# A change to a kernel

A Trainium2 kernel in raw Bass. Each change is traced through the code before it is run; then its result is given, and at the end why.

## The inputs

From the reference program:

~~~python
kernel_name = 'mk_recurrent_d2_jaxref_r8_4d415b'
~~~

The reference program's inputs, by name, type and shape:

~~~text
L0_attn_x: float32 [4, 512, 128]
L0_attn_global_token: float32 [1, 1, 128]
L0_attn_qkv_w: float32 [384, 128]
L0_attn_proj_w: float32 [128, 128]
L0_attn_proj_b: float32 [128]
L0_ffn_router_weight: float32 [8, 128]
L0_ffn_router_bias: float32 [8]
L0_ffn_gate_up_proj: float32 [8, 128, 512]
L0_ffn_gate_up_bias: float32 [8, 512]
L0_ffn_down_proj: float32 [8, 256, 128]
L0_ffn_down_bias: float32 [8, 128]
L1_attn_w_qkv: float32 [3072, 128]
L1_attn_w_out: float32 [128, 1024]
L1_attn_rel_bias: float32 [255, 16]
L1_ffn_router_W: float32 [128, 15]
L1_ffn_router_b: float32 [15]
L1_ffn_sW1: float32 [128, 128]
L1_ffn_sb1: float32 [128]
L1_ffn_sW2: float32 [128, 128]
L1_ffn_sb2: float32 [128]
L1_ffn_eW1: float32 [15, 128, 128]
L1_ffn_eb1: float32 [15, 128]
L1_ffn_eW2: float32 [15, 128, 128]
L1_ffn_eb2: float32 [15, 128]
~~~

## The kernel

This version passes the check below. Parts that the changes do not touch are left out, as marked.

~~~python
from contextlib import ExitStack
import concourse.bass as bass
from concourse import mybir
P = 128
F32 = mybir.dt.float32
F16 = mybir.dt.float16
BF16 = mybir.dt.bfloat16
ALU = mybir.AluOpType
ACT = mybir.ActivationFunctionType
AXX = mybir.AxisListType.X
B, S, C = 4, 512, 128
TPB = S // P
NT = B * TPB
H = 16
D0, D1 = C // H, 64
NH = B * H
G = 4
NG = NH // G
BLK = 64
NBLK = S // BLK + 1
KPAD = 5 * P
E0, TOP0, I0 = 8, 2, 256
E1, TOP1 = 15, 3
NE1 = E1 + 1
ALPHA, LIMIT, EPS = 1.702, 7.0, 1e-5
BIG = -1.0e30
FIRST = [1, 128, 256, 384, 512]
WIDTH = [513 - f for f in FIRST]
BASE = [0, WIDTH[0], WIDTH[0] + WIDTH[1], sum(WIDTH[:3]), sum(WIDTH[:4])]
PW = sum(WIDTH)
QT = [(1, 127), (128, 128), (256, 128), (384, 128), (512, 1)]
class Mem:
    def __init__(self, nc, ctx):
        self.nc, self.ctx = nc, ctx
    def sb(self, name, shape, dt=F32):
        return self.ctx.enter_context(self.nc.sbuf_tensor(name, shape, dt))
    def ps(self, name, shape, dt=F32):
        return self.ctx.enter_context(self.nc.psum_tensor(name, shape, dt))
    def sem(self, name):
        return self.ctx.enter_context(self.nc.semaphore(name))
def own_chain(eng, sem):
    count = [0]
    def link(ins):
        count[0] += 1
        ins.then_inc(sem, 1)
        eng.wait_ge(sem, count[0])
    return link
def three_passes(nc, out, wh, wl, xh, xl):
    nc.tensor.matmul(out, wh, xl, start=True, stop=False)
    nc.tensor.matmul(out, wl, xh, start=False, stop=False)
    return nc.tensor.matmul(out, wh, xh, start=False, stop=True)
def layer_norm_phase(nc, tag, x, xh, xl, ident, glob, loads=None, fills=None):
    with ExitStack() as ctx:
# ... lines 54 to 65 left out
        block = ctx.enter_context(nc.Block())
        if loads is not None:
            block.sync(loads)
        if fills is not None:
            block.gpsimd(fills)
        @block.vector
        def _(dve):
# ... lines 73 to 85 left out
            for b in range(B):
                dve.wait_ge(hi_ready, b + 1)
                nc.vector.tensor_tensor(xl[:, b, 1:1 + S], xt[:, b, :], xh[:, b, 1:1 + S],
                                        ALU.subtract)
            if glob is not None:
                for b in range(B):
                    ins = nc.vector.tensor_copy(xh[:, b, 0:1], glob[:])
# ... lines 93 to 96 left out
        def _(act):
            act.wait_ge(var_ready, 1)
            nc.scalar.activation(rstd[:], rstd[:], ACT.Sqrt).then_inc(std_ready, 1)
            for b in range(B):
                act.wait_ge(xt_ready, b + 1)
                nc.scalar.activation(xh[:, b, 1:1 + S], xt[:, b, :], ACT.Copy).then_inc(hi_ready, 1)
        @block.tensor
        def _(pe):
            for t in range(NT):
                pe.wait_ge(xn_ready, t + 1)
                ins = nc.tensor.transpose(xt[:, t // TPB, (t % TPB) * P:(t % TPB + 1) * P],
                                          xn[:, t, :], ident[:])
                if t % TPB == TPB - 1:
                    ins.then_inc(xt_ready, 1)
def project0_phase(nc, k, xh, xl, w, q4, kz, v0):
    with ExitStack() as ctx:
# ... lines 113 to 142 left out
        def own_head(eng, b, g, j):
            out, own = kz[:, b * 16 + (4 * g + j), 0:S], k["own"][:, j:j + 1]
            if eng is nc.scalar:
                return eng.activation(out, k4[:, g % 2, :], ACT.Copy, scale=own)
            if eng is nc.gpsimd:
                return eng.tensor_tensor(out, k4[:, g % 2, :], own.to_broadcast([P, S]), ALU.mult)
            return eng.tensor_scalar(out, k4[:, g % 2, :], own, None, ALU.mult)
        @block.gpsimd
        def _(pool):
            pool.sem_inc(pool_spread, 2)
            with pool.Fori(0, B) as b:
                for g in range(4):
                    pool.wait_ge(k4_ready, b * 4 + (g + 1))
                    own_head(nc.gpsimd, b, g, 3).then_inc(pool_spread, 1)
# ... lines 157 to 204 left out
        def _(act):
            act.preload_act_table(ACT.Exp)
            act.sem_inc(act_spread, 2)
            def spread(b, g):
                act.wait_ge(k4_ready, b * 4 + (g + 1))
                act.sem_inc(passed, 1)
                own_head(nc.scalar, b, g, 2).then_inc(act_spread, 1)
            with act.Fori(0, B) as b:
                for u in range(8):
                    act.wait_ge(acc_ready, b * 8 + (u + 1))
                    act.wait_ge(acc_free, b * 8 + (u + 3))
                    nc.scalar.activation(signed[:, u % 2, :], acc[:, u % 4, :], ACT.Copy,
                                         scale=k["sign_q"] if u % 2 == 0 else k["sign_k"]
                                         ).then_inc(signed_ready, 1)
                    if u % 2 == 1 and u > 1:
                        spread(b, u // 2 - 1)
                spread(b, 3)
# ... lines 222 to 257 left out
def by_groups(eng, count, slot, per=4):
    for c in range(per):
        slot(0, c, c == 0, False)
    with eng.Fori(1, count - 1) as k:
        for c in range(per):
            slot(k, c, False, False)
    for c in range(per):
        slot(count - 1, c, False, c == per - 1)
def shift(k, c, by, per=4):
    return k + (c + by) // per, (c + by) % per
def attention0_phase(nc, k, q4, kz, v0, z0, loads):
    scale = float(D0) ** -0.5
    with ExitStack() as ctx:
# ... lines 271 to 297 left out
        def _(pe):
            def scores(kk, c, u):
                n = kk * 4 + c
                pe.wait_ge(smax_free, n * 2 + (u + 1))
                for i in (2 * u, 2 * u + 1):
                    w = 5 * BLK if u == 0 else S
                    ins = nc.tensor.matmul(smax[:, u, i % 2, 0:w], q4[:, kk, i * P:(i + 1) * P],
                                           kz[:, n, 0:w], start=True, stop=True)
                if u == 0:
                    ins = nc.tensor.matmul(smax[:, 0, 0, 5 * BLK:5 * BLK + 1],
                                           q4[:, kk, 3 * P:4 * P], kz[:, n, S:S + 1],
                                           start=True, stop=True)
                ins.then_inc(smax_ready, 1)
            def transposed(kk, c, u):
                n = kk * 4 + c
                pe.wait_ge(st_free, n * 3 + (u + 1))
                for ch in ((0,), (1,), (2, 3, 4))[u]:
                    col = BASE[ch] - BASE[2] if u == 2 else 0
                    first = FIRST[ch]
                    keys = slice(ch * P, (ch + 1) * P)
                    nc.tensor.matmul(st[:, u, col:col + WIDTH[ch]], kz[:, n, keys],
                                     q4[:, kk, first - 1:S], start=True, stop=False)
                    if ch < 4:
                        w = P * ch + BLK - first
                        nc.tensor.matmul(st[:, u, col:col + w], k["mask_keys"][:, 0, :],
                                         k["mask_cols"][:, 0:w], start=False, stop=False)
                    else:
                        nc.tensor.matmul(st[:, u, col:col + 1], k["mask_keys"][:, 1, :],
                                         k["mask_cols"][:, 0:1], start=False, stop=False)
                    for i in range(max(ch - 1, 0), TPB):
                        lo = max(first - 1, i * P)
                        at = col + lo - (first - 1)
                        w = (i + 1) * P - lo
                        ins = nc.tensor.matmul(st[:, u, at:at + w],
                                               mx[:, c % 2, i:i + 1].to_broadcast([P, P]),
                                               k["neg_id16"][:, P - w:P],
                                               start=False, stop=i == TPB - 1)
                ins.then_inc(st_ready, 1)
            def weighted(kk, c):
                n = kk * 4 + c
                pe.wait_ge(hi_ready, n + 1)
                pe.wait_ge(lo_ready, n + 3)
                if c % 2 == 0:
                    pe.wait_ge(o_free, kk * 2 + (c // 2 + 1))
                for qi, (q0, cnt) in enumerate(QT):
                    ob = o[0:cnt, c % 2, qi, :]
                    for ch in range(qi + 1):
                        a = BASE[ch] + q0 - FIRST[ch]
                        nc.tensor.matmul(ob, ph[:, c, a:a + cnt], v0[:, n, ch, :],
                                         start=ch == 0, stop=False)
                        ins = nc.tensor.matmul(ob[:, 0:D0 + 1], pl[:, c, a:a + cnt],
                                               v0[:, n, ch, 0:D0 + 1], start=False,
                                               stop=ch == qi)
                ins.then_inc(pv_done, 1)
# ... lines 352 to 354 left out
            scores(0, 0, 1)
            def slot(kk, c, first, final):
                if not final:
                    scores(*shift(kk, c, 1), 0)
                    scores(*shift(kk, c, 1), 1)
                pe.wait_ge(mx_ready, kk * 4 + (c + 1))
                for u in range(3):
                    transposed(kk, c, u)
                if not (isinstance(kk, int) and kk == 0 and c < 2):
                    weighted(*shift(kk, c, -2))
            by_groups(pe, NG, slot)
            weighted(NG - 1, 2)
            weighted(NG - 1, 3)
        @block.vector
        def _(dve):
# ... lines 370 to 389 left out
            def normalise(kk, c):
                n = kk * 4 + c
                dve.wait_ge(pv_done, n + 5)
                nc.vector.reciprocal(r[:, c // 2], o[:, :, :, D0]).then_inc(r_ready, 1)
                dve.wait_ge(r_ready, kk * 2 + (c // 2 + 1))
                nc.vector.tensor_tensor(
                    zu[:, c // 2], o[:], r[:, c // 2].unsqueeze(3).to_broadcast(
                        [P, 2, 5, 2 * D0 + 1]), ALU.mult).then_inc(o_free, 1)
                dve.wait_ge(o_free, kk * 2 + (c // 2 + 2))
                parts = zu[:, c // 2].rearrange("p h t d -> p t h d")
                nc.vector.tensor_tensor(z0[:, :, bass.ds(kk * 4 + (c - 1), 2), :],
                                        parts[:, :, :, 0:D0], parts[:, :, :, D0 + 1:], ALU.add)
            maxima(0, 0)
            def slot(kk, c, first, final):
                if c % 2 == 0 and not (isinstance(kk, int) and kk == 0):
                    normalise(*shift(kk, c, -3))
                if not final:
                    maxima(*shift(kk, c, 1))
            by_groups(dve, NG, slot)
            normalise(NG - 1, 1)
            normalise(NG - 1, 3)
        @block.scalar
        def _(act):
            act.sem_inc(st_free, 3)
            act.preload_act_table(ACT.Exp)
            def slot(kk, c, first, final):
                n = kk * 4 + c
                act.wait_ge(lo_ready, n + 1)
                act.wait_ge(pv_done, n + 1)
                for u in range(3):
                    a, w = BASE[u], (PW - BASE[2] if u == 2 else WIDTH[u])
                    act.wait_ge(st_ready, n * 3 + (u + 1))
                    nc.scalar.activation(p32[:, c % 2, a:a + w], st[:, u, 0:w],
                                         ACT.Exp, scale=scale).then_inc(st_free, 1)
                act.wait_ge(st_free, n * 3 + 6)
                nc.scalar.activation(ph[:, c, :], p32[:, c % 2, :], ACT.Copy
                                     ).then_inc(hi_ready, 1)
            by_groups(act, NG, slot)
        @block.gpsimd
        def _(pool):
            pool.sem_inc(lo_ready, 2)
            def slot(kk, c, first, final):
                n = kk * 4 + c
                pool.wait_ge(hi_ready, n + 1)
                pool.wait_ge(pv_done, n + 1)
                nc.gpsimd.tensor_tensor(pl[:, c, :], p32[:, c % 2, :], ph[:, c, :],
                                        ALU.subtract).then_inc(lo_ready, 1)
            by_groups(pool, NG, slot)
# ... lines 438 to 446 left out
        def turn(b):
            for qi, (q0, cnt) in enumerate(QT):
                ins = nc.tensor.transpose(zt[:, b % 2, q0 - 1:q0 - 1 + cnt],
                                          z0[0:cnt, qi, b * H:(b + 1) * H, :],
                                          k["id"][0:cnt, 0:cnt])
            ins.then_inc(zt_ready, 1)
# ... lines 453 to 463 left out
    def out_read(pe):
        pe.wait_ge(s_ready, B)
    def scalar(act):
        for b in range(B):
            act.wait_ge(zt_ready, b + 1)
            if b >= 2:
                act.wait_ge(out_ready, b - 1)
            nc.scalar.activation(zts[:, b % 2, :], zt[:, b % 2, :], ACT.Copy
                                 ).then_inc(zts_ready, 1)
    def vector(dve):
        for b in range(B):
            dve.wait_ge(out_ready, b + 1)
            nc.vector.tensor_tensor(
                s[:, b * TPB:(b + 1) * TPB, :], out[:, b, :].rearrange("p (t c) -> p t c", t=TPB),
                w["proj0_b"][:].unsqueeze(1).to_broadcast([P, TPB, C]), ALU.add
                ).then_inc(s_ready, 1)
# ... lines 480 to 545 left out
        def _(act):
            act.wait_ge(shifted, 1)
            nc.scalar.activation(e[:], e[:], ACT.Exp).then_inc(exp_ready, 1)
            job["scalar"](act)
            for b in range(B):
                act.wait_ge(ct_ready, b + 1)
                nc.scalar.activation(cts[:, b, :], ct[0:n_all, b % 2, :], ACT.Copy
                                     ).then_inc(cts_ready, 1)
# ... lines 554 to 563 left out
            def turn(b):
                for i in range(TPB):
                    ins = nc.tensor.transpose(ct[0:n_all, b % 2, i * P:(i + 1) * P],
                                              cw[:, b * TPB + i, :], k["id"][:])
                ins.then_inc(ct_ready, 1)
# ... lines 569 to 582 left out
def experts0_phase(nc, k, xh, xl, w, cw, acc):
    U = 2 * B
    with ExitStack() as ctx:
# ... lines 586 to 609 left out
        def before(e, u, by, per=U):
            ge, gu_ = shift(e, u, -by, per)
            return None if isinstance(ge, int) and ge < 0 else (ge, gu_)
        @block.gpsimd
        def _(pool):
            pool.sem_inc(gs_ready, 4)
            def slot(e, u, first, final):
                pool.wait_ge(sig_ready, e * U + (u + 1))
                nc.gpsimd.tensor_tensor(sig[:, u % 4, :], gate[:, u % 4, :], sig[:, u % 4, :],
                                        ALU.mult).then_inc(gs_ready, 1)
            by_groups(pool, E0, slot, U)
        @block.scalar
        def _(act):
# ... lines 623 to 626 left out
            def sigmoid(e, u):
                act.wait_ge(gate_ready, e * U + (u + 1))
                act.wait_ge(hid_ready, e * U + (u + 5))
                nc.scalar.activation(sig[:, u % 4, :], gate[:, u % 4, :], ACT.Sigmoid,
                                     scale=ALPHA).then_inc(sig_ready, 1)
            def slot(e, u, first, final):
                n1 = e * U + (u + 1)
                act.wait_ge(gate_made, n1)
                act.wait_ge(gs_ready, n1)
                act.sem_inc(passed, 1)
                nc.scalar.activation(gate[:, u % 4, :], gu[:, u % 2, 0, :], ACT.Identity,
                                     bias=w["gu_b"][:, e, u % 2:u % 2 + 1]
                                     ).then_inc(gate_biased, 1)
                if not first:
                    sigmoid(*before(e, u, 1))
                act.wait_ge(up_made, n1)
# ... lines 643 to 649 left out
        def _(dve):
# ... lines 651 to 656 left out
            def product(e, u):
                dve.wait_ge(up_ready, e * U + (u + 1))
                dve.wait_ge(gs_ready, e * U + (u + 5))
                dve.wait_ge(out_ready, e * (U // 2) + (u // 2 + 1))
                nc.vector.tensor_tensor(hid[:, u % 4, :], up[:, u, :], sig[:, u % 4, :],
                                        ALU.mult).then_inc(hid_ready, 1)
            def accumulate(e, b):
                g = e * B + b
                dve.wait_ge(out_ready, g + 3)
                dve.wait_ge(out_free, g + 1)
                for i in range(TPB):
                    t = b * TPB + i
                    ins = nc.vector.scalar_tensor_tensor(
                        acc[:, t, :], out[:, b % 4, i * C:(i + 1) * C], cw[:, t, bass.ds(e, 1)],
                        acc[:, t, :], ALU.mult, ALU.add)
                ins.then_inc(out_free, 1)
            def slot(e, u, first, final):
                dve.wait_ge(gate_biased, e * U + (u + 3))
                nc.vector.tensor_scalar(gate[:, u % 4, :], gate[:, u % 4, :], LIMIT, None, ALU.min
                                        ).then_inc(gate_ready, 1)
                if before(e, u, 2):
                    product(*before(e, u, 2))
                dve.wait_ge(up_biased, e * U + (u + 3))
                nc.vector.tensor_scalar(up[:, u, :], up[:, u, :], LIMIT + 1.0, 1.0 - LIMIT,
                                        ALU.min, ALU.max).then_inc(up_ready, 1)
                if u % 2 == 0 and before(e, u // 2, 3, B):
                    accumulate(*before(e, u // 2, 3, B))
            by_groups(dve, E0, slot, U)
# ... lines 685 to 689 left out
        def _(pe):
            pe.sem_inc(out_ready, 2)
            pe.wait_ge(w_ready, 2)
            def down(e, b):
                pe.wait_ge(hid_ready, e * U + (2 * b + 10))
                pe.wait_ge(out_free, e * B + (b + 1))
                for i in range(TPB):
                    for half in range(2):
                        ins = nc.tensor.matmul(out[:, b % 4, i * C:(i + 1) * C],
                                               hid[:, (2 * b + half) % 4, i * P:(i + 1) * P],
                                               w["down"][:, e, half, :],
                                               start=half == 0, stop=half == 1)
                ins.then_inc(out_ready, 1)
            def slot(e, u, first, final):
                b, half = u // 2, u % 2
                pe.wait_ge(gate_biased, e * U + (u + 1))
                pe.wait_ge(up_biased, e * U + (u + 1))
                for s, made in ((0, gate_made), (1, up_made)):
                    rows = slice(s * I0 + half * P, s * I0 + (half + 1) * P)
                    three_passes(nc, gu[:, u % 2, s, :], wh[:, e, rows], wl[:, e, rows],
                                 xh[:, b, 1:1 + S], xl[:, b, 1:1 + S]).then_inc(made, 1)
                if half == 1 and before(e, b, 2, B):
                    down(*before(e, b, 2, B))
            by_groups(pe, E0, slot, U)
            down(E0 - 1, B - 2)
            down(E0 - 1, B - 1)
def experts1_phase(nc, k, xh, xl, w, cw, acc):
    with ExitStack() as ctx:
# ... lines 718 to 735 left out
        def before(e, b, by):
            pe_, pb = shift(e, b, -by)
            return None if isinstance(pe_, int) and pe_ < 0 else (pe_, pb)
        @block.scalar
        def _(act):
            act.sem_inc(hid_ready, 4)
            act.preload_act_table(ACT.Relu)
            def slot(e, b, first, final):
                n = e * B + b
                act.wait_ge(a_ready, n + 1)
                act.wait_ge(lo_ready, n + 1)
                act.wait_ge(out_ready, n + 1)
                act.sem_inc(passed, 1)
                for to in (hid, hh):
                    ins = nc.scalar.activation(to[:, b, :], a[:, b, :], ACT.Relu,
                                               bias=w["e1_b"][:, bass.ds(e, 1)])
                ins.then_inc(hid_ready, 1)
            by_groups(act, NE1, slot)
        @block.vector
        def _(dve):
# ... lines 756 to 764 left out
            def accumulate(e, b):
                n = e * B + b
                dve.wait_ge(out_ready, n + 5)
                dve.wait_ge(out_free, n + 1)
                for i in range(TPB):
                    t = b * TPB + i
                    ins = nc.vector.scalar_tensor_tensor(
                        acc[:, t, :], out[:, b, i * C:(i + 1) * C], cw[:, t, bass.ds(e, 1)],
                        acc[:, t, :], ALU.mult, ALU.add)
                ins.then_inc(out_free, 1)
            by_groups(dve, NE1, lambda e, b, first, final: accumulate(e, b))
        @block.gpsimd
        def _(pool):
            pool.sem_inc(lo_ready, 4)
            def slot(e, b, first, final):
                n = e * B + b
                pool.wait_ge(hid_ready, n + 5)
                pool.wait_ge(out_ready, n + 1)
                nc.gpsimd.tensor_tensor(hl[:, b, :], hid[:, b, :], hh[:, b, :], ALU.subtract
                                        ).then_inc(lo_ready, 1)
            by_groups(pool, NE1, slot)
        @block.tensor
        def _(pe):
            pe.sem_inc(out_ready, 4)
            pe.wait_ge(w_ready, 2)
            def down(e, b):
                n = e * B + b
                pe.wait_ge(lo_ready, n + 5)
                pe.wait_ge(out_free, n + 1)
                for i in range(TPB):
                    part = slice(i * P, (i + 1) * P)
                    ins = three_passes(nc, out[:, b, part], hh[:, b, part], hl[:, b, part],
                                       w2h[:, e, :], w2l[:, e, :])
                ins.then_inc(out_ready, 1)
            def slot(e, b, first, final):
                pe.wait_ge(hid_ready, e * B + (b + 1))
                three_passes(nc, a[:, b, :], w1h[:, e, :], w1l[:, e, :],
                             xh[:, b, 1:1 + S], xl[:, b, 1:1 + S]).then_inc(a_ready, 1)
                if before(e, b, 3):
                    if isinstance(e, int) and e == 0:
                        pe.wait_ge(w_ready, 4)
                    down(*before(e, b, 3))
            by_groups(pe, NE1, slot)
            for b in range(1, B):
                down(NE1 - 1, b)
def update_phase(nc, tag, x, s, acc, out_dram=None):
    with ExitStack() as ctx:
        m = Mem(nc, ctx)
        sig = m.sb(f"{tag}_sig", [P, NT, C])
        sig_ready = m.sem(f"{tag}_sig_ready")
        prod_ready = m.sem(f"{tag}_prod_ready")
        gated = m.sem(f"{tag}_gated")
        x_ready = m.sem(f"{tag}_x_ready")
        stored = m.sem(f"{tag}_stored")
        block = ctx.enter_context(nc.Block())
        part = lambda t, b: t[:, b * TPB:(b + 1) * TPB, :]
        @block.scalar
        def _(act):
            for b in range(B):
                nc.scalar.activation(part(sig, b), part(acc, b), ACT.Sigmoid
                                     ).then_inc(sig_ready, 1)
        @block.gpsimd
        def _(pool):
            for b in range(B):
                nc.gpsimd.tensor_tensor(part(s, b), part(s, b), part(acc, b), ALU.mult
                                        ).then_inc(prod_ready, 1)
        @block.vector
        def _(dve):
            for b in range(B):
                dve.wait_ge(sig_ready, b + 1)
                dve.wait_ge(prod_ready, b + 1)
                nc.vector.tensor_tensor(part(s, b), part(s, b), part(sig, b), ALU.mult
                                        ).then_inc(gated, 1)
                dve.wait_ge(gated, b + 1)
                nc.vector.tensor_tensor(part(x, b), part(x, b), part(s, b), ALU.add
                                        ).then_inc(x_ready, 1)
        if out_dram is not None:
            @block.sync
            def _(sp):
                for b in range(B):
                    sp.wait_ge(x_ready, b + 1)
                    sp.dma_start(out_dram[b].rearrange("(t p) c -> p t c", p=P), part(x, b)
                                 ).then_inc(stored, 16)
                sp.wait_ge(stored, 16 * B)
def prepare1_phase(nc, k, rb_scratch, rb, han, wqk, wv, w):
    with ExitStack() as ctx:
        m = Mem(nc, ctx)
        tab = m.sb("r1_tab", [H, 2, 3 * P])
        parts = m.sb("r1_parts", [H, 3, 3 * P], F16)
        chain = m.sem("r1_chain")
        parts_ready = m.sem("r1_parts_ready")
        saved = m.sem("r1_saved")
        loaded = m.sem("r1_loaded")
        block = ctx.enter_context(nc.Block())
        @block.vector
        def _(dve):
            link = own_chain(dve, chain)
            link(nc.vector.memset(tab[:], 0.0))
            nc.vector.tensor_scalar(tab[:, 0, P:P + 255], rb[:, 0, :], rb[:, 0, 0:1], None,
                                    ALU.subtract)
            link(nc.vector.tensor_scalar(tab[:, 1, 0:255], rb[:, 1, :], rb[:, 0, 0:1], None,
                                         ALU.subtract))
            nc.vector.tensor_copy(parts[:, 0, :], tab[:, 0, :])
            link(nc.vector.tensor_copy(parts[:, 2, :], tab[:, 1, :]))
            nc.vector.tensor_tensor(parts[:, 1, :], tab[:, 0, :], parts[:, 0, :], ALU.subtract
                                    ).then_inc(parts_ready, 1)
            nc.vector.tensor_copy(wqk[:, 0], w["qk1"][:])
            link(nc.vector.tensor_copy(wv[:, 0, :], w["v1"][:]))
            nc.vector.tensor_tensor(wqk[:, 1], w["qk1"][:], wqk[:, 0], ALU.subtract)
            nc.vector.tensor_tensor(wv[:, 1, :], w["v1"][:], wv[:, 0, :], ALU.subtract)
        @block.sync
        def _(sp):
            sp.wait_ge(parts_ready, 1)
            sp.dma_start(rb_scratch.rearrange("a h n -> h a n"), parts[:]).then_inc(saved, 16)
            sp.wait_ge(saved, 16)
            for a in range(3):
                src = bass.AP(rb_scratch.tensor, a * H * 3 * P, [[1, P], [3 * P, H], [1, 2 * P]])
                sp.dma_start(han[:, a], src).then_inc(loaded, 16)
            sp.wait_ge(loaded, 48)
def attention1_phase(nc, k, xh, xl, wqk, wv, han, z1, loads):
    DV = D1 + 1
    Q, K = slice(0, D1), slice(D1, P)
    scale = float(D1) ** -0.5
    with ExitStack() as ctx:
        m = Mem(nc, ctx)
        smax = m.ps("a1_smax", [P, 2, S])
        st = m.ps("a1_st", [P, 3, S])
        o = m.ps("a1_o", [P, S])
        qk = m.ps("a1_qk", [P, S])
        vp = m.ps("a1_vp", [P, S])
        q1 = m.sb("a1_q1", [P, 4, S], F16)
        k1 = m.sb("a1_k1", [P, 4, S], F16)
        q2 = m.sb("a1_q2", [P, 4, S], F16)
        k2 = m.sb("a1_k2", [P, 4, S], F16)
        v1 = m.sb("a1_v1", [P, 4, TPB, 2 * D1 + 1], F16)
        mx = m.sb("a1_mx", [P, 2, TPB], F16)
        p32 = m.sb("a1_p32", [P, 2, TPB, S])
        ph = m.sb("a1_ph", [P, 2, TPB, S], F16)
        pl = m.sb("a1_pl", [P, 2, TPB, S], F16)
        r = m.sb("a1_r", [P, TPB])
        qk_made = m.sem("a1_qk_made")
        q_high = m.sem("a1_q_high")
        k_high = m.sem("a1_k_high")
        qk_split = m.sem("a1_qk_split")
        v_made = m.sem("a1_v_made")
        v_high = m.sem("a1_v_high")
        v_split = m.sem("a1_v_split")
        smax_ready = m.sem("a1_smax_ready")
        smax_free = m.sem("a1_smax_free")
        st_ready = m.sem("a1_st_ready")
        st_free = m.sem("a1_st_free")
        hi_ready = m.sem("a1_hi_ready")
        lo_ready = m.sem("a1_lo_ready")
        pv_done = m.sem("a1_pv_done")
        r_ready = m.sem("a1_r_ready")
        o_free = m.sem("a1_o_free")
        preset = m.sem("a1_preset")
        block = ctx.enter_context(nc.Block())
        block.sync(loads)
        UNITS = TPB + 1
        def bank(b, i):
            return (UNITS * b + i) % 2
        @block.tensor
        def _(pe):
            def project_qk(h, b):
                pe.wait_ge(qk_split, h * B + (b + 1))
                three_passes(nc, qk[:], wqk[:, 0, h, :], wqk[:, 1, h, :],
                             xh[:, b, 1:1 + S], xl[:, b, 1:1 + S]).then_inc(qk_made, 1)
            def project_v(h, b):
                pe.wait_ge(v_split, h * B + (b + 1))
                cols = bass.ds(h * D1, D1)
                for t in range(TPB):
                    a = 1 + t * P
                    ins = three_passes(nc, vp[:, t * D1:(t + 1) * D1], xh[:, b, a:a + P],
                                       xl[:, b, a:a + P], wv[:, 0, cols], wv[:, 1, cols])
                ins.then_inc(v_made, 1)
            def scores(h, b, i):
                n = h * B + b
                if i == 0:
                    pe.wait_ge(qk_split, n + 2)
                pe.wait_ge(smax_free, n * UNITS + (i + 1))
                ins = nc.tensor.matmul(smax[:, bank(b, i), :], q1[:, b, i * P:(i + 1) * P],
                                       k1[:, b, :], start=True, stop=i < 2)
                if i >= 2:
                    ins = nc.tensor.matmul(smax[:, bank(b, i), 0:(i - 1) * P], k["anti16"],
                                           han[:, 2, h, (3 - i) * P:2 * P],
                                           start=False, stop=True)
                ins.then_inc(smax_ready, 1)
            def row_of_maxima(h, b):
                n = h * B + b
                pe.wait_ge(smax_free, n * UNITS + 6)
                for i in range(TPB):
                    ins = nc.tensor.matmul(smax[0:1, bank(b, TPB), i * P:(i + 1) * P],
                                           mx[:, b % 2, i:i + 1], k["neg_id16"],
                                           start=True, stop=True)
                ins.then_inc(smax_ready, 1)
            def transposed(h, b, ch):
                n = h * B + b
                if ch == 0:
                    pe.wait_ge(smax_free, n * UNITS + 7)
                pe.wait_ge(st_free, n * TPB + (4, 2, 3, 5)[ch])
                ob = st[:, ch % 3, :]
                keys = slice(ch * P, (ch + 1) * P)
                nc.tensor.matmul(ob, k2[:, b, keys], q2[:, b, :], start=True, stop=False)
                ins = nc.tensor.matmul(ob, k1[:, b, keys], q1[:, b, :], start=False,
                                       stop=ch >= 2)
                for part in range(2 if ch < 2 else 0):
                    ins = nc.tensor.matmul(ob[:, (2 + ch) * P:S], k["anti16"],
                                           han[:, part, h, 0:(2 - ch) * P], start=False,
                                           stop=part == 1)
                ins.then_inc(st_ready, 1)
            def weighted(h, b, u):
                n = h * B + b
                if u == 0:
                    pe.wait_ge(v_split, n + 2)
                    pe.wait_ge(o_free, n + 1)
                    pe.wait_ge(lo_ready, n * 2 + 6)
                for i in (2 * u, 2 * u + 1):
                    ob = o[:, i * DV:(i + 1) * DV]
                    for ch in range(TPB):
                        cols = slice(i * P, (i + 1) * P)
                        nc.tensor.matmul(ob, pl[:, b % 2, ch, cols], v1[:, b, ch, 0:DV],
                                         start=ch == 0, stop=False)
                        nc.tensor.matmul(ob[:, 0:D1], ph[:, b % 2, ch, cols],
                                         v1[:, b, ch, DV:], start=False, stop=False)
                        ins = nc.tensor.matmul(ob, ph[:, b % 2, ch, cols], v1[:, b, ch, 0:DV],
                                               start=False, stop=ch == TPB - 1)
                if u == 1:
                    ins.then_inc(pv_done, 1)
            pe.sem_inc(pv_done, 2)
            pe.wait_ge(preset, 2)
            for b in range(2):
                project_qk(0, b)
                project_v(0, b)
            for i in range(TPB):
                scores(0, 0, i)
            row_of_maxima(0, 0)
            def slot(h, b, first, final):
                ahead = None if isinstance(h, int) and h == H - 1 and b >= 2 else shift(h, b, 2)
                for i in range(TPB):
                    if not final:
                        scores(*shift(h, b, 1), i)
                    transposed(h, b, i)
                    if i == 0 and ahead:
                        project_qk(*ahead)
                    if i == 1 and ahead:
                        project_v(*ahead)
                    if i >= 2 and not first:
                        weighted(*shift(h, b, -1), i - 2)
                if not final:
                    row_of_maxima(*shift(h, b, 1))
            by_groups(pe, H, slot)
            weighted(H - 1, B - 1, 0)
            weighted(H - 1, B - 1, 1)
        @block.vector
        def _(dve):
            dve.sem_inc(qk_split, 1)
            dve.sem_inc(v_split, 1)
            dve.sem_inc(smax_free, 2)
            dve.sem_inc(o_free, 1)
            nc.vector.memset(k2[Q], 0.0)
            nc.vector.memset(q2[Q], 0.0).then_inc(preset, 1)
            dve.wait_ge(preset, 1)
            nc.vector.memset(k2[0:1], 1.0)
            nc.vector.memset(v1[:, :, :, D1:DV], 1.0).then_inc(preset, 1)
            def low_q(h, b):
                dve.wait_ge(q_high, h * B + (b + 1))
                nc.vector.tensor_copy(q2[K, b, :], q1[Q, b, :])
                nc.vector.scalar_tensor_tensor(q1[K, b, :], qk[Q], scale, q1[Q, b, :],
                                               ALU.mult, ALU.subtract)
            def low_k(h, b):
                dve.wait_ge(k_high, h * B + (b + 1))
                nc.vector.tensor_copy(k1[Q, b, :], k1[K, b, :])
                nc.vector.tensor_tensor(k2[K, b, :], qk[K], k1[K, b, :], ALU.subtract
                                        ).then_inc(qk_split, 1)
            def low_v(h, b):
                dve.wait_ge(v_high, h * B + (b + 1))
                nc.vector.tensor_tensor(
                    v1[:, b, :, DV:], vp[:, 0:TPB * D1].rearrange("p (t d) -> p t d", t=TPB),
                    v1[:, b, :, 0:D1], ALU.subtract).then_inc(v_split, 1)
            def maximum(h, b, i):
                dve.wait_ge(smax_ready, (h * B + b) * UNITS + (i + 1))
                nc.vector.reduce_max(mx[:, b % 2, i:i + 1], smax[:, bank(b, i), :], AXX
                                     ).then_inc(smax_free, 1)
            def keep_row(h, b):
                dve.wait_ge(smax_ready, (h * B + b) * UNITS + UNITS)
                nc.vector.tensor_copy(q2[0:1, b, :], smax[0:1, bank(b, TPB), :]
                                      ).then_inc(smax_free, 1)
            def normalise(h, b):
                n = h * B + b
                dve.wait_ge(pv_done, n + 3)
                ob = o[:, 0:TPB * DV].rearrange("p (t d) -> p t d", t=TPB)
                nc.vector.reciprocal(r[:], ob[:, :, D1]).then_inc(r_ready, 1)
                dve.wait_ge(r_ready, n + 1)
                nc.vector.tensor_tensor(z1[:, b * TPB:(b + 1) * TPB, bass.ds(h * D1, D1)],
                                        ob[:, :, 0:D1],
                                        r[:].unsqueeze(2).to_broadcast([P, TPB, D1]), ALU.mult
                                        ).then_inc(o_free, 1)
            dve.wait_ge(preset, 2)
            low_q(0, 0)
            low_k(0, 0)
            low_v(0, 0)
            low_q(0, 1)
            low_k(0, 1)
            for i in range(TPB):
                maximum(0, 0, i)
            keep_row(0, 0)
            def slot(h, b, first, final):
                ahead = None if isinstance(h, int) and h == H - 1 and b >= 2 else shift(h, b, 2)
                if not final:
                    maximum(*shift(h, b, 1), 0)
                    low_v(*shift(h, b, 1))
                    maximum(*shift(h, b, 1), 1)
                if ahead:
                    low_q(*ahead)
                if not final:
                    maximum(*shift(h, b, 1), 2)
                if ahead:
                    low_k(*ahead)
                if not final:
                    maximum(*shift(h, b, 1), 3)
                if not first:
                    normalise(*shift(h, b, -1))
                if not final:
                    keep_row(*shift(h, b, 1))
            by_groups(dve, H, slot)
            normalise(H - 1, B - 1)
        @block.scalar
        def _(act):
            act.sem_inc(st_free, 4)
            act.preload_act_table(ACT.Exp)
            act.wait_ge(preset, 2)
            def high_q(h, b):
                act.wait_ge(qk_made, h * B + (b + 1))
                nc.scalar.activation(q1[Q, b, :], qk[Q], ACT.Copy, scale=scale
                                     ).then_inc(q_high, 1)
            def high_k(h, b):
                act.wait_ge(qk_made, h * B + (b + 1))
                nc.scalar.activation(k1[K, b, :], qk[K], ACT.Copy).then_inc(k_high, 1)
            def high_v(h, b):
                act.wait_ge(v_made, h * B + (b + 1))
                nc.scalar.activation(
                    v1[:, b, :, 0:D1], vp[:, 0:TPB * D1].rearrange("p (t d) -> p t d", t=TPB),
                    ACT.Copy).then_inc(v_high, 1)
            def exponent(h, b, ch):
                n = h * B + b
                act.wait_ge(st_ready, n * TPB + (ch + 1))
                act.wait_ge(lo_ready, n * 2 + (ch // 2 + 1))
                nc.scalar.activation(p32[:, b % 2, ch, :], st[:, ch % 3, :], ACT.Exp
                                     ).then_inc(st_free, 1)
            def high_p(h, b, u):
                n = h * B + b
                act.wait_ge(st_free, n * TPB + (2 * u + 6))
                act.wait_ge(pv_done, n + 1)
                nc.scalar.activation(ph[:, b % 2, 2 * u:2 * u + 2, :],
                                     p32[:, b % 2, 2 * u:2 * u + 2, :], ACT.Copy
                                     ).then_inc(hi_ready, 1)
            high_q(0, 0)
            high_k(0, 0)
            high_v(0, 0)
            high_q(0, 1)
            high_k(0, 1)
            def slot(h, b, first, final):
                ahead = None if isinstance(h, int) and h == H - 1 and b >= 2 else shift(h, b, 2)
                exponent(h, b, 0)
                if not final:
                    high_v(*shift(h, b, 1))
                if ahead:
                    high_q(*ahead)
                exponent(h, b, 1)
                if ahead:
                    high_k(*ahead)
                exponent(h, b, 2)
                high_p(h, b, 0)
                exponent(h, b, 3)
                high_p(h, b, 1)
            by_groups(act, H, slot)
        @block.gpsimd
        def _(pool):
            pool.sem_inc(lo_ready, 4)
            def slot(h, b, first, final):
                n = h * B + b
                for u in range(2):
                    half = slice(2 * u, 2 * u + 2)
                    pool.wait_ge(hi_ready, n * 2 + (u + 1))
                    pool.wait_ge(pv_done, n + 1)
                    nc.gpsimd.tensor_tensor(pl[:, b % 2, half, :], p32[:, b % 2, half, :],
                                            ph[:, b % 2, half, :], ALU.subtract
                                            ).then_inc(lo_ready, 1)
            by_groups(pool, H, slot)
def out1_job(nc, m, k, z1, w, s):
    NK = H * D1 // P
    zt = m.ps("o1_zt", [P, 4, S])
    out = m.ps("o1_out", [P, 2, S])
    zts = m.sb("o1_zts", [P, 2, NK, P])
    zt_ready = m.sem("o1_zt_ready")
    zts_ready = m.sem("o1_zts_ready")
    out_ready = m.sem("o1_out_ready")
    s_ready = m.sem("o1_s_ready")
    def turned(t):
        return zt[:, t % 2 * 2:t % 2 * 2 + 2, :].rearrange("p a (c n) -> p (a c) n", n=P)
    def tensor(pe):
        def turn(t):
            if t >= 2:
                pe.wait_ge(zts_ready, t - 1)
            for c in range(NK):
                ins = nc.tensor.transpose(turned(t)[:, c, :], z1[:, t, c * P:(c + 1) * P],
                                          k["id"])
            ins.then_inc(zt_ready, 1)
        turn(0)
        for t in range(NT):
            if t + 1 < NT:
                turn(t + 1)
            pe.wait_ge(zts_ready, t + 1)
            if t >= 2:
                pe.wait_ge(s_ready, t - 1)
            for c in range(NK):
                ins = nc.tensor.matmul(out[:, t % 2, 0:C], zts[:, t % 2, c, :],
                                       w["out1"][:, c, :], start=c == 0, stop=c == NK - 1)
            ins.then_inc(out_ready, 1)
    def out_read(pe):
        pe.wait_ge(s_ready, NT)
    def scalar(act):
        def store(t):
            act.wait_ge(out_ready, t + 1)
            nc.scalar.activation(s[:, t, :], out[:, t % 2, 0:C], ACT.Copy).then_inc(s_ready, 1)
        for t in range(NT):
            act.wait_ge(zt_ready, t + 1)
            if t >= 2:
                act.wait_ge(out_ready, t - 1)
            nc.scalar.activation(zts[:, t % 2], turned(t), ACT.Copy).then_inc(zts_ready, 1)
            if t >= 1:
                store(t - 1)
        store(NT - 1)
    return {"tensor": tensor, "scalar": scalar, "vector": lambda dve: None, "out_read": out_read,
            "banks": (zt, out)}
CONSTS = [("id", P), ("neg_id", P), ("anti", P), ("mask_keys", 2 * P), ("mask_cols", BLK),
          ("block_mask", TPB * NBLK), ("low_q", 1), ("low_k", 1), ("sign_q", 1), ("sign_k", 1),
          ("own", G)]
def program(nc, a, out, stop=99):
    with ExitStack() as ctx:
        m = Mem(nc, ctx)
        x = m.sb("x", [P, NT, C])
        s = m.sb("s", [P, NT, C])
        acc = m.sb("acc", [P, NT, C])
        xh = m.sb("xh", [P, B, S + 2], F16)
        xl = m.sb("xl", [P, B, S + 2], F16)
        cw = m.sb("cw", [P, NT, NE1])
        const = m.sb("const", [P, sum(n for _, n in CONSTS)])
        neg16 = m.sb("neg16", [P, P], F16)
        anti16 = m.sb("anti16", [P, P], F16)
        mask_keys = m.sb("mask_keys", [P, 2, P], BF16)
        mask_cols = m.sb("mask_cols", [P, BLK], BF16)
        glob = m.sb("glob", [P, 1])
        rb = m.sb("rb", [H, 2, 255])
        w = {
            "qk0": m.sb("w_qk0", [P, 2, 4, P]), "v0": m.sb("w_v0", [P, C]),
            "proj0": m.sb("w_proj0", [P, C]), "proj0_b": m.sb("w_proj0_b", [P, C]),
            "gu_b": m.sb("w_gu_b", [P, E0, 4]),
            "e1_b": m.sb("w_e1_b", [P, NE1]),
        }
        r0 = {"router": m.sb("r0_w", [P, E0]), "router_b": m.sb("r0_wb", [P, E0]),
              "out_b": m.sb("r0_ob", [E0, C])}
        r1 = {"router": m.sb("r1_w", [P, E1]), "router_b": m.sb("r1_wb", [P, E1]),
              "out_b": m.sb("r1_ob", [NE1, C])}
        k, at = {}, 0
        for name, n in CONSTS:
            k[name] = const[:, at:at + n]
            at += n
        k32 = dict(k)
        k["block_mask"] = k["block_mask"].rearrange("p (t b) -> p t b", t=TPB)
        k["neg_id16"], k["anti16"] = neg16[:], anti16[:]
        k["mask_keys"], k["mask_cols"] = mask_keys[:], mask_cols[:]
        first_loads = m.sem("first_loads")
        x_loads = m.sem("x_loads")
        more_loads = m.sem("more_loads")
        gu_loads = m.sem("gu_loads")
        zeroed = m.sem("zeroed")
        expert_loads = m.sem("expert_loads")
        late_loads = m.sem("late_loads")
        with nc.Block() as block:
            @block.sync
            def _(sp):
                for b in range(B):
                    sp.dma_start(x[:, b * TPB:(b + 1) * TPB, :],
                                 a["x"][b].rearrange("(t p) c -> p t c", p=P)).then_inc(x_loads, 16)
                sp.wait_ge(x_loads, 16 * B)
            @block.scalar
            def _(act):
                act.dma_start(const[:], a["const"]).then_inc(first_loads, 16)
                act.dma_start(glob[:], a["glob"]).then_inc(first_loads, 16)
                act.dma_start(w["qk0"][:], a["qk0"]).then_inc(first_loads, 16)
                act.dma_start(w["v0"][:], a["v0"]).then_inc(first_loads, 16)
                act.wait_ge(first_loads, 64)
        with nc.Block() as block:
            @block.vector
            def _(dve):
                nc.vector.tensor_copy(neg16[:], k32["neg_id"])
                nc.vector.tensor_copy(anti16[:], k32["anti"])
                nc.vector.tensor_copy(mask_cols[:], k32["mask_cols"])
                nc.vector.tensor_copy(mask_keys[:].rearrange("p a b -> p (a b)"),
                                      k32["mask_keys"])
        def loads1(sp):
            for dst, src in ((w["proj0"], "proj0"), (r0["router"], "router0"),
                             (r0["out_b"], "down_b"), (w["gu_b"], "gu_b"),
                             (r1["router"], "router1"),
                             (r1["out_b"], "e1_b2"), (w["e1_b"], "e1_b1"), (rb, "rb")):
                sp.dma_start(dst[:], a[src]).then_inc(more_loads, 16)
            for dst, src in ((w["proj0_b"], "proj0_b"), (r0["router_b"], "router0_b"),
                             (r1["router_b"], "router1_b")):
                sp.dma_start(dst[:], a[src].partition_broadcast(P)).then_inc(more_loads, 16)
            sp.wait_ge(more_loads, 11 * 16)
        def loads_gu(sp):
            sp.dma_start(w["gu"][:], a["gu"]).then_inc(gu_loads, 16)
            sp.dma_start(w["down"][:], a["down"]).then_inc(gu_loads, 16)
            sp.wait_ge(gu_loads, 32)
        def loads2(sp):
            sp.dma_start(w["qk1"][:], a["qk1"]).then_inc(expert_loads, 16)
            sp.dma_start(w["v1"][:], a["v1"]).then_inc(expert_loads, 16)
            sp.wait_ge(expert_loads, 32)
        def loads3(sp):
            sp.dma_start(w["out1"][:], a["out1"]).then_inc(late_loads, 16)
            sp.wait_ge(late_loads, 16)
        def loads4(sp):
            sp.dma_start(w["e1_w1"][:], a["e1_w1"]).then_inc(late_loads, 16)
            sp.dma_start(w["e1_w2"][:], a["e1_w2"]).then_inc(late_loads, 16)
            sp.wait_ge(late_loads, 48)
# ... lines 1292 to 1298 left out
                def fills(pool):
                    nc.gpsimd.memset(kz[:, :, S + 1:KPAD], 0.0)
                    nc.gpsimd.memset(v0[:, :, TPB, :], 0.0).then_inc(zeroed, 1)
                    pool.wait_ge(zeroed, 1)
                    nc.gpsimd.memset(v0[:, :, :, D0:D0 + 1], 1.0)
# ... lines 1304 to 1382 left out
def kernel(**inputs):
# ... lines 1384 to 1389 left out
    a = {n: nc.dram_tensor(f"in_{n}", v.shape, mb.dt.from_np(v.dtype), kind="ExternalInput").ap()
         for n, v in arrays.items()}
    a["rb_scratch"] = nc.dram_tensor("rb_scratch", (3, H, 3 * P), mb.dt.float16,
                                     kind="Internal").ap()
    out = nc.dram_tensor("out", (B, S, C), mb.dt.float32, kind="ExternalOutput").ap()
# ... lines 1395 to 1398 left out
~~~

## The check

Each version is built for the chip and then run in the instruction-level simulator with its race detector on. The run must end, and the outputs must be finite and agree with the reference within bounds. A version can fail by a data race, a semaphore race, a deadlock, NaN or inf, wrong values, a read of memory that it has not written, or a refusal by the build. The simulator fills memory that was never written with NaN and refuses most reads of bytes that still belong to an earlier tile.

## Change 1, to the kernel above

~~~diff
--- before.py
+++ after.py
@@ -1004,15 +1004,17 @@
                 for i in range(TPB):
                     if not final:
                         scores(*shift(h, b, 1), i)
+                    if i == 0 and ahead:
+                        project_v(*ahead)
                     transposed(h, b, i)
                     if i == 0 and ahead:
                         project_qk(*ahead)
-                    if i == 1 and ahead:
-                        project_v(*ahead)
-                    if i >= 2 and not first:
-                        weighted(*shift(h, b, -1), i - 2)
+                if not first:
+                    weighted(*shift(h, b, -1), 0)
                 if not final:
                     row_of_maxima(*shift(h, b, 1))
+                if not first:
+                    weighted(*shift(h, b, -1), 1)
             by_groups(pe, H, slot)
             weighted(H - 1, B - 1, 0)
             weighted(H - 1, B - 1, 1)
@@ -1083,10 +1085,10 @@
                     low_k(*ahead)
                 if not final:
                     maximum(*shift(h, b, 1), 3)
+                if not final:
+                    keep_row(*shift(h, b, 1))
                 if not first:
                     normalise(*shift(h, b, -1))
-                if not final:
-                    keep_row(*shift(h, b, 1))
             by_groups(dve, H, slot)
             normalise(H - 1, B - 1)
         @block.scalar
~~~

### Trace

1. The diff, in order.
 - PE `slot`, first hunk: `project_v(*ahead)` moves from after `transposed(h, b, 1)` to between `scores(next, 0)` and `transposed(h, b, 0)`. It touches bank `vp` and semaphores `v_split`, `v_made`.
 - PE `slot`: `weighted(prev, 0)` moves from inside i == 2 to after the loop, and `weighted(prev, 1)` to after `row_of_maxima(next)`. These touch `o`, `ph`, `pl`, `v1`, `lo_ready`, `o_free`, `pv_done`.
 - DVE `slot`: `keep_row(next)` now precedes `normalise(prev)`. It touches `smax`, `q2` row 0, `smax_free`, `o`, `o_free`.
 - No shape or allocation changes.

2. The moved `project_v`, first trip: `by_groups` calls `slot(0, 0, True, False)`. `ahead = shift(0, 0, 2)` = (0, 2). `pe.wait_ge(v_split, h * B + (b + 1))` therefore asks for `v_split` >= 3. The DVE presets it to 1, and `low_v(0, 0)` in the prologue brings it to 2. The third increment can only come from `low_v(0, 1)`, in the DVE's first slot.

3. Can the DVE reach `low_v(0, 1)`? Its slot starts with `maximum(0, 1, 0)`, waiting for `smax_ready` >= 6. Prologue scores give 4, `row_of_maxima(0, 0)` gives 5, and `scores(0, 1, 0)` gives 6. The PE issues those scores before `project_v(0, 2)`. Their wait is `smax_free` >= 6, and presets 2 plus four prologue maxima give 6, with `keep_row(0, 0)` making 7. Their `qk_split` >= 3 is met by 1 plus two `low_k`. This part proceeds.

4. `low_v(0, 1)` next waits for `v_high` >= 2. `high_v(0, 0)` in the ACT prologue gives 1. The prologue continues with `high_q(0, 1)` and `high_k(0, 1)` but has no `high_v(0, 1)`. That call stands in ACT slot 0, after `exponent(0, 0, 0)`. The product it needs, `v_made` = 2, was issued by the PE prologue, so only ACT's position matters.

5. `exponent(0, 0, 0)` executes `act.wait_ge(st_ready, n * TPB + (ch + 1))`, that is `st_ready` >= 1. No preset raises `st_ready`. Its only increment is at the end of `transposed`. The first `transposed(0, 0, 0)` now stands after `project_v(0, 2)` in the PE stream. The other wait, `lo_ready` >= 1, is covered by the preset 4.

6. Is there another route for any edge? The chain is PE `v_split` >= 3, DVE `v_high` >= 2, ACT `st_ready` >= 1, and back to a PE instruction behind the first wait. Each engine has its own in-order instruction stream, as the Trainium skill's overview and PSUM pages describe. The TensorE page allows an LDWEIGHTS to be pulled ahead of running matmuls, but the matmuls of `transposed` stay in order. GpSimd waits for `hi_ready` >= 1, which ACT raises later still. The cycle closes. In the old order `transposed(0, 0, 0)` came before the wait, which released ACT.

7. A middle trip, n = 8 (h = 2, b = 0), gives the same shape: `project_v(2, 2)` needs `v_split` >= 11. Preset 1 plus `low_v` of indices 0 to 8 gives 10. `low_v` of index 9 needs `high_v` behind `exponent(2, 0, 0)`, which needs `st_ready` >= 33 from the later `transposed`. At the last trip, (15, 3), `ahead` is None and no such wait exists, but it is never reached.

8. The `weighted` move, ignoring the cycle, at n = 1: `weighted(0, 0, 0)` asks for `v_split` >= 2, `o_free` >= 1 and `lo_ready` >= 6. The last is 4 plus the two pool halves of index 0, enabled by slot 0's exponents. `row_of_maxima` uses `smax`, separate from `o`; its insertion between the halves leaves the `o` accumulations intact, since each i opens and closes its own group.

9. The DVE swap at n = 1: `keep_row(0, 2)` waits for `smax_ready` >= 15, supplied by `row_of_maxima(0, 2)`. That asks for `smax_free` >= 16: 2 + 10 + 4 maxima = 16, all before `keep_row`. `normalise(0, 0)` waits for `pv_done` >= 3, raised by the later `weighted(0, 0, 1)`, which needs nothing from `keep_row` or from this `normalise`. At the last slot both `next` calls are skipped and `normalise` alone remains. No cycle or unordered access here.

10. Weighing: the swap and the split of `weighted` hold up. The moved `project_v` forms a three-engine wait cycle in the very first slot of `attention1_phase`, on every schedule, before any output is written. Lines left out belong to other phases and cannot raise these local semaphores. The forecast is a hang.

Verdict before the run: it deadlocks (chance of passing: 2 in 100).

### Result

The version deadlocked.

~~~text
DeadlockException: Deadlock detected!
simulate(): machine quiescent with 41 timeline(s) still parked — deadlock:
  core 0 I-4425: parked on SemWait { wait: SyncWait { sync_type: semaphore, id: 188, ant_name: Some("a1_v_split"), wait_mode: sem_ge_imm, wait_value: Some(3), wait_reg: None }, receive_overhead_ns: 29 }
  core 0 I-5859: parked on SemWait { wait: SyncWait { sync_type: semaphore, id: 187, ant_name: Some("a1_v_high"), wait_mode: sem_ge_imm, wait_value: Some(2), wait_reg: None }, receive_overhead_ns: 7 }
~~~

## Trying a fix

Steps 2, 4 and 5 found this: I-4425 is `project_v(0, 2)` at `a1_v_split` >= 3, I-5859 `low_v(0, 1)` at `a1_v_high` >= 2. The repair must issue `transposed(h, b, 0)` before that wait; placing `project_v` straight after it keeps it early.

~~~diff
--- before.py
+++ after.py
@@ -1005,7 +1005,7 @@
                     if not final:
                         scores(*shift(h, b, 1), i)
+                    transposed(h, b, i)
                     if i == 0 and ahead:
                         project_v(*ahead)
-                    transposed(h, b, i)
                     if i == 0 and ahead:
                         project_qk(*ahead)
~~~

`transposed(n, 0)` now raises `st_ready` to 4n + 1, so `exponent`, `high_v(n + 1)` and `low_v(n + 1)` can run before `project_v(n + 2)` needs `v_split` >= n + 3. That chain needs no `project_qk(n + 2)` result. The `vp` and `v1` reuse stays covered by `v_split` and `v_made`. The later `weighted` halves and swapped `keep_row` could hide a second fault, but their counts close, so a pass is likely. Chance of passing: 93 in 100.

The patched version passed the check.

The run confirms that the patched version ends with accepted outputs; it was not run on a chip. The patch cures the fault: `project_v(*ahead)` still precedes `project_qk(*ahead)` but gives up its place before `transposed(h, b, 0)`. "The repair must issue `transposed(h, b, 0)` before that wait" is false: ACT's `high_v(*shift(h, b, 1))` could instead move before `exponent(h, b, 0)`, which no run tested. No run tested a hunk alone.

## Why change 1 failed

The rule comes from the code: a wait cannot precede, on its own engine, work that its increment depends on. The old order kept `transposed(h, b, 0)` and `transposed(h, b, 1)` ahead of `project_v(*ahead)`, so ACT could always pass its exponent. On a chip it would hang too (not run): the Trainium skill's page on debugging hangs lists unsatisfiable semaphore waits as a cause.

The trace in hindsight. The forecast of the trace was right, and by the real cause; steps 2, 4, 5 and 6 decided it and hold. Recounted, the waits of 11 and 33 in step 7, and 15, 16 and 3 in step 9, agree with the code. The patched version keeps the moved `weighted` calls and the `keep_row` before `normalise`, so its pass supports steps 8 and 9 in the simulator. No step rests on left-out lines: every increment of these semaphores is printed.

To carry over. When an instruction with a wait is moved earlier in one engine's stream, follow the increment it waits for through every engine's own order, and check that none of it needs an instruction that now stands behind the wait, starting with the first slot and the prologue's counts.
